# A change to a kernel

A Trainium2 kernel in Tile for eight cores. Each change is traced through the code before it is run; then its result is given, and at the end why.

## The inputs

From the reference program:

~~~python
kernel_name = 'mk_decoder_postln_d1_seqx_r2_06634d'
~~~

The reference program's inputs, by name, type and shape, before any split over the cores:

~~~text
x: bfloat16 [8, 512, 512]
ctx_2048: bfloat16 [8, 512, 1024]
mask_BxS2_fk1: bfloat16 [8, 512]
L0_attn_pos: bfloat16 [1023, 1, 512]
L0_attn_in_proj_weight: bfloat16 [1536, 512]
L0_attn_in_proj_bias: bfloat16 [1536]
L0_attn_pos_proj_weight: bfloat16 [512, 512]
L0_attn_pos_proj_bias: bfloat16 [512]
L0_attn_out_proj_weight: bfloat16 [512, 512]
L0_attn_out_proj_bias: bfloat16 [512]
L0_attn_r_w_bias: bfloat16 [16, 32]
L0_attn_r_r_bias: bfloat16 [16, 32]
L0_xattn_W_src: bfloat16 [1024, 1024]
L0_xattn_b_src: bfloat16 [1024]
L0_xattn_W_tgt: bfloat16 [512, 512]
L0_xattn_b_tgt: bfloat16 [512]
L0_xattn_W_out: bfloat16 [512, 1024]
L0_xattn_b_out: bfloat16 [512]
L0_ffn_w1: bfloat16 [2048, 512]
L0_ffn_b1: bfloat16 [2048]
L0_ffn_w2: bfloat16 [512, 2048]
L0_ffn_b2: bfloat16 [512]
~~~

## The kernel

This version passes the check below. Lines that stand in the diff are not repeated here, as marked.

~~~python
import numpy as np
import ml_dtypes
import concourse.bass as bass
from concourse import mybir
F32 = mybir.dt.float32
BF = mybir.dt.bfloat16
F16 = mybir.dt.float16
ALU = mybir.AluOpType
ACT = mybir.ActivationFunctionType
AX = mybir.AxisListType
ALL8 = ("core_a", "core_b", "hbm")
GROUPS = [list(range(8))]
def input_shard_spec():
    return {
        "x": (None, ALL8, None),
        "ctx_2048": (ALL8, None, None),
        "mask_BxS2_fk1": (ALL8, None),
        "L0_attn_pos_proj_bias": (ALL8,),
        "L0_attn_pos_proj_weight": (ALL8, None),
        "L0_attn_out_proj_weight": (ALL8, None),
        "L0_xattn_W_src": (ALL8, None),
        "L0_xattn_W_tgt": (ALL8, None),
        "L0_xattn_W_out": (ALL8, None),
        "L0_ffn_w1": (ALL8, None),
        "L0_ffn_w2": (None, ALL8),
    }
def _consts():
    bf = ml_dtypes.bfloat16
    ident = np.eye(128, dtype=np.float32).astype(bf)
    rel = np.zeros((128, 4, 4, 4, 8), np.float32)
    for hg in range(4):
        for h4 in range(4):
            for j in range(8):
                rel[hg * 32 + h4 * 8 + j, h4, hg, :, j] = 1.0
    ind = np.zeros((128, 128), np.float32)
    for q in range(128):
        ind[(q % 32) // 8, q] = 1.0
    neg = np.zeros((128, 16, 4, 8), np.float32)
    for p in range(4):
        neg[p] = -1e30
        neg[p, :, p, :] = 0.0
# ... lines 42 to 48 stand in the diff
    out = outs[0]
    c_ident, c_rest = _consts()
    d_ident = nc.inline_tensor(c_ident, name="c_ident")
    d_rest = nc.inline_tensor(c_rest, name="c_rest")
    from contextlib import ExitStack
    with ExitStack() as es:
# ... lines 55 to 66 stand in the diff
        natI = P.tile([128, 12, 512], BF, name="natI", tag="gA")
        wi = ins["L0_attn_in_proj_weight"]
        def load_i(c):
            nc.sync.dma_start(
                out=natI[:, 4 * c : 4 * c + 4, :],
                in_=wi[512 * c : 512 * c + 512, :].rearrange("(m p) e -> p m e", p=128),
            )
        for i in range(4):
            nc.scalar.dma_start(
                out=xn[:, i, :],
                in_=ins["x"][:, 16 * i : 16 * i + 16, :].rearrange("t s e -> s t e"),
            )
        load_i(0)
        brow = P.tile([64, 128], BF, name="brow")
        def bload(r0, n, src, eng=None):
            (eng or nc.sync).dma_start(out=brow[r0 : r0 + n, :], in_=src.rearrange("(c p) -> c p", p=128))
        bload(0, 8, ins["L0_attn_in_proj_bias"][0:1024], nc.scalar)
# ... lines 84 to 90 stand in the diff
        for k in range(2):
            nc.scalar.dma_start(
                out=brow[16:17, 64 * k : 64 * k + 64],
                in_=ins["L0_attn_pos_proj_bias"][:].rearrange("(o p) -> o p", o=1),
            )
        load_i(2)
        rows = P.tile([1, 4, 512], BF, name="rows")
        def rload(k, src, eng):
            eng.dma_start(out=rows[:, k, :], in_=src.rearrange("(o p) -> o p", o=1))
# ... lines 100 to 111 stand in the diff
        nc.sync.dma_start(out=natC[64:128, :], in_=ins["L0_xattn_W_tgt"][:, :])
        ctxn = P.tile([128, 4, 1024], BF, name="ctxn", tag="gC")
        nc.sync.dma_start(out=ctxn[:], in_=ins["ctx_2048"][0, :, :].rearrange("(i p) f -> p i f", p=128))
        natD = natW[:, 512:1024]
        nc.sync.dma_start(out=natD[0:64, :], in_=ins["L0_xattn_W_out"][:, 0:512])
        nc.sync.dma_start(out=natD[64:128, :], in_=ins["L0_xattn_W_out"][:, 512:1024])
        nat1 = natW[:, 1024:2048].rearrange("p (a e) -> p a e", a=2)
        nc.sync.dma_start(out=nat1, in_=ins["L0_ffn_w1"][:, :].rearrange("(a p) e -> p a e", p=128))
        nat2 = natW[:, 2048:3072].rearrange("p (d h) -> p d h", d=4)
        nc.sync.dma_start(out=nat2, in_=ins["L0_ffn_w2"][:, :].rearrange("(d p) h -> p d h", p=128))
        brow2 = P.tile([64, 128], BF, name="brow2")
        def bload2(r0, n, src):
            nc.sync.dma_start(out=brow2[r0 : r0 + n, :], in_=src.rearrange("(c p) -> c p", p=128))
        bload2(0, 4, ins["L0_xattn_b_src"][0:512])
        bload2(4, 4, ins["L0_xattn_b_tgt"][:])
        bload2(8, 16, ins["L0_ffn_b1"][:])
        bload2(24, 4, ins["mask_BxS2_fk1"][0, :])
        rload(1, ins["L0_attn_out_proj_bias"][:], nc.sync)
        rload(2, ins["L0_xattn_b_src"][512:1024], nc.sync)
        rload(3, ins["L0_xattn_b_out"][:], nc.sync)
        maskb = P.tile([128, 512], BF, name="maskb")
# ... lines 133 to 142 stand in the diff
        def evac(dst, src):
            flip[0] ^= 1
            if flip[0]:
# ... lines 146 to 156 stand in the diff
            return t
# ... lines 158 to 171 stand in the diff
        bqw = P.tile([128, 4], F32, name="bqw")
# ... lines 173 to 179 stand in the diff
        vS = P.tile([128, 4, 512], BF, name="vS", tag="t2")
        for m in range(4):
            ps = psb()
            for e in range(4):
                nc.tensor.matmul(ps[:], wI[:, e, 128 * m : 128 * m + 128], xT[:, e, :], start=(e == 0), stop=(e == 3))
            nc.scalar.activation(qT[:, m, :], ps[:], ACT.Identity, bias=bqw[:, m : m + 1])
            nc.vector.tensor_scalar(qrT[:, m, :], ps[:], bqr[:, m : m + 1], None, ALU.add)
        posT = P.tile([128, 4, 16], BF, name="posT")
        t = tp([posn[0:15, 128 * e : 128 * e + 128] for e in range(4)])
        nc.vector.tensor_copy(posT[:, :, 0:15], t[:, :, 0:15])
        sP = P.tile([128, 4, 2, 64], BF, name="sP")
        t = tp([natP[:, 128 * e : 128 * e + 128] for e in range(4)])
        nc.vector.tensor_copy(sP[:, :, 0, :], t[:, :, 0:64])
        nc.scalar.copy(sP[:, :, 1, :], t[:, :, 0:64])
        pps = PS.tile([128, 16], F32, name="pps", tag="ps")
        for e in range(4):
            nc.tensor.matmul(pps[:, 0:15], sP[:, e, :, :].rearrange("p a f -> p (a f)"), posT[:, e, 0:15], start=(e == 0), stop=(e == 3))
        pmine = P.tile([128, 16], BF, name="pmine")
# ... lines 198 to 203 stand in the diff
        sD = P.tile([128, 4, 128], BF, name="sD", tag="u3")
        s1 = P.tile([128, 4, 256], BF, name="s1", tag="u1")
        s2 = P.tile([128, 2, 512], F16, name="s2", tag="u2")
        wSrc = P.tile([128, 8, 8, 128], BF, name="wSrc", tag="gW")
        wO = P.tile([128, 8, 4, 64], BF, name="wO")
        wT = P.tile([128, 4, 8, 64], BF, name="wT")
# ... lines 210 to 215 stand in the diff
            ps = psb()
# ... lines 217 to 282 stand in the diff
                ALU.mult,
            )
        hps = psb("hps")
        hv = hps[:].rearrange("p (s t) -> p t s", t=8)
        for hg in range(4):
            qv = qrT[:, hg, :].rearrange("p (s t) -> p t s", t=8)
            for i in range(8):
                nc.tensor.matmul(
                    hv[32 * hg : 32 * hg + 32, i, :], pbd[:, i, hg, :, :].rearrange("p h j -> p (h j)"), qv[:, i, :], start=True, stop=True
                )
        hsb = P.tile([128, 512], BF, name="hsb")
        nc.vector.tensor_copy(hsb[:], hps[:])
# ... lines 295 to 335 stand in the diff
                    for j in range(4):
# ... lines 337 to 343 stand in the diff
                            tile_position=(32 * j, 32 * r),
                        )
# ... lines 346 to 352 stand in the diff
            nc.vector.bn_stats(st[:], r)
            mv = W4.tile([128, 2], F32, name="mv")
            nc.vector.bn_aggr(mv[:], st[:])
            rstd = W4.tile([128, 1], F32, name="rstd")
            ve = W4.tile([128, 1], F32, name="ve")
            nc.vector.tensor_scalar(ve[:], mv[:, 1:2], 1e-5, None, ALU.add)
            nc.gpsimd.tensor_tensor(rstd[:], ve[:], mhalf[:], ALU.pow)
            if act:
                nmr = W4.tile([128, 1], F32, name="nmr")
                nc.vector.scalar_tensor_tensor(nmr[:], mv[:, 0:1], -1.0, rstd[:], ALU.mult, ALU.mult)
                nc.scalar.activation(dst, r, ACT.Identity, bias=nmr[:], scale=rstd[:])
# ... lines 364 to 370 stand in the diff
            for e in range(4):
                nc.tensor.matmul(
                    ps[:, 128 * e : 128 * e + 128], xT[:, e, 128 * i : 128 * i + 128], ident[:],
                    start=False, stop=False, skip_group_check=True,
# ... lines 375 to 457 stand in the diff
            nc.tensor.matmul(ps[:], one1[:], rows[:, 3, :], start=True, stop=False, skip_group_check=True)
            for e in range(4):
                x1t = xA[:, e, 2 * i : 2 * i + 2, :].rearrange("p r f -> p (r f)")
                nc.tensor.matmul(ps[:], x1t, wD[:, :, e, 0:64], start=False, stop=False, skip_group_check=True)
                nc.tensor.matmul(ps[:, 128 * e : 128 * e + 128], x1t, ident[:], start=False, stop=False, skip_group_check=True)
            for e in range(4):
                nc.tensor.matmul(ps[:], updT[:, e, 128 * i : 128 * i + 128], wD[:, :, e, 64:128], start=False, stop=(e == 3), skip_group_check=True)
            layernorm(ps[:], x2[:, i, :], act=True)
            t = tp([x2[:, i, 128 * e : 128 * e + 128] for e in range(4)])
            evac(x2T[:, :, 128 * i : 128 * i + 128], t[:])
        b1a = P.tile([128, 16], F32, name="b1a")
        nc.vector.tensor_scalar(b1a[:], bU[:, 8:24], 256.0, None, ALU.mult)
        b1b = P.tile([128, 16], F32, name="b1b")
        nc.vector.tensor_scalar(b1b[:], bU[:, 8:24], 2.0**28, None, ALU.mult)
# ... lines 472 to 490 stand in the diff
                    nc.tensor.matmul(ps[:], hq[:, c, 128 * i : 128 * i + 128], w2[:, c // 2, c % 2, :], start=(c == 0), stop=(c == 15))
                o16 = W4.tile([128, 512], F16, name="o16", tag="h0")
                nc.vector.scalar_tensor_tensor(o16[:], ps[:], 2.0**-16, b2q[:], ALU.mult, ALU.add)
                r3 = W4.tile([128, 512], F32, name="r3", tag="f0")
                nc.vector.tensor_tensor(r3[:], o16[:], x2[:, i, :], ALU.add)
                x3 = P.tile([128, 512], BF, name=f"x3_{i}", tag=f"u{i}")
                layernorm(r3[:], x3[:])
                fin = P.tile([128, 8, 512], BF, name=f"fin{i}", tag=("gA", "gB", "gC", "gD")[i])
                with tc.collective(replica_groups=GROUPS, shared_outs=[fin[:]], sems=1) as cc:
                    inc = cc.remote_dma_broadcast_einops(fin[:], x3[:], remote_sem=cc.sems[0], repeat="R p f -> S p R f")
                    cc.wait_inc(cc.sems[0], inc, acquire=[fin[:]])
                nc.sync.dma_start(out=out[:, 128 * i : 128 * i + 128, :].rearrange("r p f -> p r f"), in_=fin[:])
~~~

## The check

Each version is built for the chip and then run in the instruction-level simulator with its race detector on. The run must end, and the outputs must be finite and agree with the reference within bounds. A version can fail by a data race, a semaphore race, a deadlock, NaN or inf, wrong values, a read of memory that it has not written, or a refusal by the build. The simulator fills memory that was never written with NaN and refuses most reads of bytes that still belong to an earlier tile. Tile gives a tile its slot at its first write; tiles of one tag take their slots in the order in which the code first writes them, while other ready work may be reordered; a deadlock over slots is found when the kernel is built. The race detector takes semaphore waits and drains, with what follows from them, as order. Queue order serves between TensorE's matmuls and transposes, except in the row-tile case below; on another engine it does not order a compute instruction's write after an earlier compute instruction's read, whatever the distance. It also counts as data races, when nothing orders them, two engines on one PSUM bank and 32-partition quadrant, reads included; two matmuls from different row tiles of one tiling mode into one bank and quadrant; and two Pool instructions in which different Q7 cores both read or both write the same 16 partitions, the cores being counted from each operand's start partition. A wait on an engine's compute instruction covers its earlier compute instructions. Most reads of SBUF or PSUM bytes last written under another tensor's name are refused, padding included.

## Change 1, to the kernel above

~~~diff
--- before.py
+++ after.py
@@ -42,7 +42,11 @@
     bm = np.zeros((128, 32), np.float32)
     for h4 in range(4):
         bm[32 * h4 : 32 * h4 + 32, 8 * h4 : 8 * h4 + 8] = 1.0
-    rest = np.concatenate([ind, bm, rel.reshape(128, 512), neg.reshape(128, 512)], axis=1)
+    bo = np.zeros((128, 4, 8), np.float32)
+    for m in range(4):
+        bo[0:64, m, 2 * m] = 1.0
+        bo[64:128, m, 2 * m + 1] = 1.0
+    rest = np.concatenate([ind, bm, rel.reshape(128, 512), neg.reshape(128, 512), bo.reshape(128, 32)], axis=1)
     return ident, rest.astype(bf)
 def kernel(tc, ins, outs):
     nc = tc.nc
@@ -55,12 +59,13 @@
         P = es.enter_context(tc.sbuf_pool(name="persist", bufs=1))
         W2 = es.enter_context(tc.sbuf_pool(name="work2", bufs=2))
         W4 = es.enter_context(tc.sbuf_pool(name="work4", bufs=4))
-        PS = es.enter_context(tc.psum_pool(name="ps", bufs=4))
-        PB = es.enter_context(tc.psum_pool(name="pb", bufs=4))
+        PS = es.enter_context(tc.psum_pool(name="ps", bufs=3))
+        PB = es.enter_context(tc.psum_pool(name="pb", bufs=2))
+        PT = es.enter_context(tc.psum_pool(name="pt", bufs=1))
         def psb(name="ps"):
             return PS.tile([128, 512], F32, name=name, tag="ps")
-        def psc(name="sc"):
-            return PB.tile([128, 512], F32, name=name, tag="sc")
+        def psc(name="st", dt=F32):
+            return PB.tile([128, 2, 512], dt, name=name, tag="st")
         ident = P.tile([128, 128], BF, name="ident")
         nc.sync.dma_start(out=ident[:], in_=d_ident[:, :])
         xn = P.tile([128, 4, 512], BF, name="xn", tag="t5")
@@ -84,7 +89,7 @@
         bload(8, 4, ins["L0_attn_r_w_bias"][:, :].rearrange("h d -> (h d)"), nc.scalar)
         bload(12, 4, ins["L0_attn_r_r_bias"][:, :].rearrange("h d -> (h d)"), nc.scalar)
         load_i(1)
-        natP = P.tile([64, 512], BF, name="natP")
+        natP = P.tile([64, 512], BF, name="natP", tag="np")
         nc.sync.dma_start(out=natP[:], in_=ins["L0_attn_pos_proj_weight"][:, :])
         posn = P.tile([16, 512], BF, name="posn")
         nc.sync.dma_start(out=posn[0:15, :], in_=ins["L0_attn_pos"][0:15, :, :].rearrange("r o e -> r (o e)"))
@@ -100,12 +105,13 @@
         rload(0, ins["L0_attn_in_proj_bias"][1024:1536], nc.scalar)
         natS = P.tile([128, 1024], BF, name="natS", tag="u4")
         nc.sync.dma_start(out=natS[:], in_=ins["L0_xattn_W_src"][:, :])
-        crest = P.tile([128, 1184], BF, name="crest")
+        crest = P.tile([128, 1216], BF, name="crest")
         nc.sync.dma_start(out=crest[:], in_=d_rest[:, :])
         cind = crest[:, 0:128]
         cbm = crest[:, 128:160]
         crel = crest[:, 160:672].rearrange("p (r c) -> p r c", r=4)
         cneg = crest[:, 672:1184]
+        cbo = crest[:, 1184:1216].rearrange("p (m h) -> p m h", m=4)
         natW = P.tile([128, 3072], BF, name="natW", tag="t6")
         natC = natW[:, 0:512]
         nc.sync.dma_start(out=natC[0:64, :], in_=ins["L0_attn_out_proj_weight"][:, :])
@@ -133,10 +139,12 @@
         nc.sync.dma_start(out=maskb[:], in_=ins["mask_BxS2_fk1"][0, :].partition_broadcast(128))
         b2b = P.tile([128, 512], BF, name="b2b")
         nc.sync.dma_start(out=b2b[:], in_=ins["L0_ffn_b2"][:].partition_broadcast(128))
-        b2q = P.tile([128, 512], F16, name="b2q")
+        b2q = P.tile([128, 512], F16, name="b2q", tag="np")
         nc.gpsimd.tensor_copy(b2q[:], b2b[:])
         one1 = P.tile([1, 128], BF, name="one1")
         nc.vector.memset(one1[:], 1.0)
+        one8 = P.tile([8, 1], BF, name="one8")
+        nc.vector.memset(one8[:], 1.0)
         mhalf = P.tile([128, 1], F32, name="mhalf")
         nc.vector.memset(mhalf[:], -0.5)
         flip = [0]
@@ -146,11 +154,11 @@
                 nc.vector.tensor_copy(dst, src)
             else:
                 nc.scalar.copy(dst, src)
-        def tp(blocks, pool=None):
-            if pool is None:
-                t = PS.tile([128, len(blocks), 128], BF, name="tp", tag="ps")
+        def tp(blocks, wide=False):
+            if wide:
+                t = PB.tile([128, len(blocks), 128], BF, name="tpw", tag="st")
             else:
-                t = PB.tile([128, len(blocks), 128], BF, name="tpb", tag="sc")
+                t = PT.tile([128, len(blocks), 128], BF, name="tp", tag="tp")
             for k, b in enumerate(blocks):
                 n = b.shape[0]
                 nc.tensor.transpose(t[:, k, 0:n], b, ident[0:n, 0:n])
@@ -158,14 +166,14 @@
         wI = P.tile([128, 4, 1536], BF, name="wI", tag="gB")
         xT = P.tile([128, 4, 512], BF, name="xT")
         def in_t(m):
-            t = tp([natI[:, m, 128 * e : 128 * e + 128] for e in range(4)], PB if m % 2 else None)
+            t = tp([natI[:, m, 128 * e : 128 * e + 128] for e in range(4)], m % 3 > 0)
             evac(wI[:, :, 128 * m : 128 * m + 128], t[:])
         for i in range(4):
-            t = tp([xn[:, i, 128 * e : 128 * e + 128] for e in range(4)], PB if i % 2 else None)
+            t = tp([xn[:, i, 128 * e : 128 * e + 128] for e in range(4)], i % 3 > 0)
             evac(xT[:, :, 128 * i : 128 * i + 128], t[:])
         for m in range(4):
             in_t(m)
-        bt_ps = PS.tile([128, 17], BF, name="bt_ps", tag="ps")
+        bt_ps = PT.tile([128, 17], BF, name="bt_ps", tag="tp")
         nc.tensor.transpose(bt_ps[:, 0:17], brow[0:17, :], ident[0:17, 0:17])
         bT = P.tile([128, 17], F32, name="bT")
         nc.vector.tensor_copy(bT[:], bt_ps[:])
@@ -173,7 +181,7 @@
         nc.vector.tensor_tensor(bqw[:], bT[:, 0:4], bT[:, 8:12], ALU.add)
         bqr = P.tile([128, 4], F32, name="bqr")
         nc.vector.tensor_tensor(bqr[:], bT[:, 0:4], bT[:, 12:16], ALU.add)
-        qq = P.tile([128, 2, 4, 512], BF, name="qq")
+        qq = P.tile([128, 2, 4, 512], BF, name="qq", tag="qq")
         qT = qq[:, 0, :, :]
         qrT = qq[:, 1, :, :]
         kT = P.tile([128, 4, 512], BF, name="kT", tag="t1")
@@ -198,6 +206,9 @@
         nc.vector.memset(pmine[:], 0.0)
         nc.vector.tensor_scalar(pmine[:, 0:15], pps[:, 0:15], bT[:, 16:17], None, ALU.add)
         pall = P.tile([128, 8, 16], BF, name="pall")
+        with tc.collective(replica_groups=GROUPS, shared_outs=[pall[:]], sems=1) as cc:
+            inc = cc.remote_dma_broadcast_einops(pall[:], pmine[:], remote_sem=cc.sems[0], repeat="R p f -> S p R f")
+            cc.wait_inc(cc.sems[0], inc, acquire=[pall[:]])
         sSrc = P.tile([128, 8, 128], BF, name="sSrc", tag="u0")
         sO = P.tile([128, 4, 64], BF, name="sO")
         sT = P.tile([128, 4, 64], BF, name="sT")
@@ -210,6 +221,9 @@
         wD = P.tile([128, 8, 4, 128], BF, name="wD")
         w1 = P.tile([128, 8, 4, 256], BF, name="w1")
         w2 = P.tile([128, 8, 2, 512], F16, name="w2")
+        t = tp([natS[:, 128 * f : 128 * f + 128] for f in range(8)], True)
+        nc.vector.tensor_copy(sSrc[:, 0:4, :], t[:, 0:4, :])
+        nc.scalar.copy(sSrc[:, 4:8, :], t[:, 4:8, :])
         for m in range(4, 8):
             in_t(m)
         for m in range(4):
@@ -217,66 +231,13 @@
             for e in range(4):
                 nc.tensor.matmul(ps[:], wI[:, e, 512 + 128 * m : 512 + 128 * m + 128], xT[:, e, :], start=(e == 0), stop=(e == 3))
             nc.scalar.activation(kT[:, m, :], ps[:], ACT.Identity, bias=bT[:, 4 + m : 5 + m])
-        t = tp([natS[:, 128 * f : 128 * f + 128] for f in range(8)])
-        nc.vector.tensor_copy(sSrc[:, 0:4, :], t[:, 0:4, :])
-        nc.scalar.copy(sSrc[:, 4:8, :], t[:, 4:8, :])
-        t = tp([natC[:, 128 * f : 128 * f + 128] for f in range(4)] + [natD[:, 128 * f : 128 * f + 128] for f in range(4)])
-        nc.vector.tensor_copy(sO[:], t[:, 0:4, 0:64])
-        nc.vector.tensor_copy(sT[:], t[:, 0:4, 64:128])
-        nc.scalar.copy(sD[:], t[:, 4:8, :])
-        t = tp([nat1[:, a, 128 * e : 128 * e + 128] for e in range(4) for a in range(2)])
-        nc.vector.tensor_copy(s1[:].rearrange("p e (a f) -> p (e a) f", a=2)[:, 0:4, :], t[:, 0:4, :])
-        nc.scalar.copy(s1[:].rearrange("p e (a f) -> p (e a) f", a=2)[:, 4:8, :], t[:, 4:8, :])
-        n2 = natW[:, 2048:3072]
-        m2 = P.tile([128, 1024], F32, name="m2", tag="t3")
-        ss2 = P.tile([128, 1024], F32, name="ss2", tag="t4")
-        q2 = P.tile([128, 4, 256], F16, name="q2", tag="t5")
-        nc.vector.scalar_tensor_tensor(ss2[:], n2, -1.0, n2, ALU.mult, ALU.max)
-        nc.vector.tensor_scalar(m2[:], ss2[:], 1.5 * 2.0**-6, 2.0**28, ALU.max, ALU.mult)
-        nc.vector.scalar_tensor_tensor(ss2[:], n2, 256.0, m2[:], ALU.mult, ALU.add)
-        nc.vector.tensor_tensor(q2[:].rearrange("p d h -> p (d h)"), m2[:], ss2[:], ALU.subtract)
-        ident16 = P.tile([128, 128], F16, name="ident16")
-        nc.vector.tensor_copy(ident16[:], ident[:])
-        t = PS.tile([128, 8, 128], F16, name="tp2", tag="ps")
-        for a in range(2):
-            for d in range(4):
-                nc.tensor.transpose(t[:, a * 4 + d, :], q2[:, d, 128 * a : 128 * a + 128], ident16[:])
-        nc.vector.tensor_copy(s2[:, 0, :], t[:, 0:4, :].rearrange("p a b -> p (a b)"))
-        nc.scalar.copy(s2[:, 1, :], t[:, 4:8, :].rearrange("p a b -> p (a b)"))
-        with tc.collective(
-            replica_groups=GROUPS,
-            shared_outs=[pall[:], wSrc[:], wO[:], wT[:], wD[:], w1[:], w2[:]],
-            sems=7,
-        ) as cc:
-            sends = [
-                (pall, pmine, "R p f -> S p R f"),
-                (wSrc, sSrc, "R p e f -> S p R e f"),
-                (wO, sO, "R p e f -> S p R e f"),
-                (wT, sT, "R p e f -> S p e R f"),
-                (wD, sD, "R p e f -> S p R e f"),
-                (w1, s1, "R p e f -> S p R e f"),
-                (w2, s2, "R p e f -> S p R e f"),
-            ]
-            incs = []
-            for k, (d, s, pat) in enumerate(sends):
-                incs.append(cc.remote_dma_broadcast_einops(d[:], s[:], remote_sem=cc.sems[k], repeat=pat))
-            for k, (d, s, pat) in enumerate(sends):
-                cc.wait_inc(cc.sems[k], incs[k], acquire=[d[:]])
-        for m in range(8, 12):
-            in_t(m)
-        for i in range(4):
-            ps = psb()
-            nc.tensor.matmul(ps[:], one1[:], rows[:, 0, :], start=True, stop=False)
-            for e in range(4):
-                nc.tensor.matmul(ps[:], xT[:, e, 128 * i : 128 * i + 128], wI[:, e, 1024:1536], start=False, stop=(e == 3))
-            evac(vS[:, i, :], ps[:])
         psb15 = P.tile([128, 4, 15], BF, name="psb15")
         pbd = P.tile([128, 8, 4, 4, 8], BF, name="pbd")
         pav = pall[:].rearrange("p (g a) f -> p g a f", a=2)
         for a in range(2):
             nc.vector.tensor_copy(psb15[64 * a : 64 * a + 64, :, :], pav[64 * a : 64 * a + 64, :, a, 0:15])
         for i in range(8):
-            nc.gpsimd.tensor_tensor(
+            nc.vector.tensor_tensor(
                 pbd[:, i, :, :, :],
                 psb15[:, :, 7 - i : 15 - i].unsqueeze(2).to_broadcast([128, 4, 4, 8]),
                 cbm.rearrange("p (h j) -> p h j", h=4).unsqueeze(1).to_broadcast([128, 4, 4, 8]),
@@ -295,41 +256,132 @@
         ctxT = P.tile([128, 4, 512], BF, name="ctxT", tag="t3")
         scale1 = float(1.0 / np.sqrt(32.0))
         pT = P.tile([128, 4, 512], BF, name="pT", tag="t4")
-        for r in range(4):
-            sp = psc("sps")
-            nc.tensor.matmul(sp[:], cind, cneg, start=True, stop=False, skip_group_check=True)
-            for i in range(4):
-                nc.tensor.matmul(
-                    sp[:, 128 * i : 128 * i + 128], hsb[:, 128 * i : 128 * i + 128], crel[:, r, :],
-                    start=False, stop=False, skip_group_check=True,
-                )
-            for i in range(4):
-                for hg in range(4):
-                    for j in range(4):
-                        tok = slice(128 * i + 32 * j, 128 * i + 32 * j + 32)
-                        co = 128 * i + 32 * hg
-                        nc.tensor.matmul(
-                            sp[32 * j : 32 * j + 32, co : co + 32],
-                            qT[32 * r : 32 * r + 32, hg, tok], kT[32 * r : 32 * r + 32, hg, tok],
-                            start=False, stop=True, skip_group_check=True,
-                            tile_position=(32 * r, 32 * j),
-                        )
-            s3 = sp[:].rearrange("p (g k) -> p g k", k=32)
-            mx = W2.tile([128, 16], F32, name="mx")
-            nc.vector.tensor_reduce(mx[:], s3, AX.X, ALU.max)
-            d = W4.tile([128, 16, 32], F32, name="dsub", tag="f0")
-            nc.vector.tensor_tensor(d[:], s3, mx[:].unsqueeze(2).to_broadcast([128, 16, 32]), ALU.subtract)
-            ex = W2.tile([128, 16, 32], F32, name="ex", tag="ex")
-            nc.scalar.activation(ex[:], d[:], ACT.Exp, scale=scale1)
-            sm = W2.tile([128, 16], F32, name="sm")
-            nc.vector.tensor_reduce(sm[:], ex[:], AX.X, ALU.add)
-            rs = W2.tile([128, 16], F32, name="rs")
-            nc.vector.reciprocal(rs[:], sm[:])
-            pn = W4.tile([128, 16, 32], BF, name="pn", tag="h0")
-            eng = nc.gpsimd if r < 3 else nc.vector
-            eng.tensor_tensor(pn[:], ex[:], rs[:].unsqueeze(2).to_broadcast([128, 16, 32]), ALU.mult)
-            nc.vector.transpose(pT[:, r, :], pn[:].rearrange("p g k -> p (g k)"))
-        ops = [psc("ops") for _ in range(4)]
+        for rr in range(2):
+            st = psc("sps")
+            for r in (2 * rr, 2 * rr + 1):
+                sp = st[:, r % 2, :]
+                nc.tensor.matmul(sp, cind, cneg, start=True, stop=False, skip_group_check=True)
+                for i in range(4):
+                    nc.tensor.matmul(
+                        sp[:, 128 * i : 128 * i + 128], hsb[:, 128 * i : 128 * i + 128], crel[:, r, :],
+                        start=False, stop=False, skip_group_check=True,
+                    )
+                for i in range(4):
+                    for hg in range(4):
+                        for j in range(4):
+                            tok = slice(128 * i + 32 * j, 128 * i + 32 * j + 32)
+                            co = 128 * i + 32 * hg
+                            nc.tensor.matmul(
+                                sp[32 * j : 32 * j + 32, co : co + 32],
+                                qT[32 * r : 32 * r + 32, hg, tok], kT[32 * r : 32 * r + 32, hg, tok],
+                                start=False, stop=True, skip_group_check=True,
+                                tile_position=(32 * r, 32 * j),
+                            )
+                s3 = sp.rearrange("p (g k) -> p g k", k=32)
+                mx = W2.tile([128, 16], F32, name="mx")
+                nc.vector.tensor_reduce(mx[:], s3, AX.X, ALU.max)
+                d = W4.tile([128, 16, 32], F32, name="dsub", tag="f0")
+                nc.vector.tensor_tensor(d[:], s3, mx[:].unsqueeze(2).to_broadcast([128, 16, 32]), ALU.subtract)
+                ex = W2.tile([128, 16, 32], F32, name="ex", tag="ex")
+                nc.scalar.activation(ex[:], d[:], ACT.Exp, scale=scale1)
+                sm = W2.tile([128, 16], F32, name="sm")
+                nc.vector.tensor_reduce(sm[:], ex[:], AX.X, ALU.add)
+                rs = W2.tile([128, 16], F32, name="rs")
+                nc.vector.reciprocal(rs[:], sm[:])
+                pn = W4.tile([128, 16, 32], BF, name="pn", tag="h0")
+                eng = nc.gpsimd if r < 2 else nc.vector
+                eng.tensor_tensor(pn[:], ex[:], rs[:].unsqueeze(2).to_broadcast([128, 16, 32]), ALU.mult)
+                nc.vector.transpose(pT[:, r, :], pn[:].rearrange("p g k -> p (g k)"))
+        for m in range(8, 12):
+            in_t(m)
+        for i in range(4):
+            ps = psb()
+            nc.tensor.matmul(ps[:], one1[:], rows[:, 0, :], start=True, stop=False)
+            for e in range(4):
+                nc.tensor.matmul(ps[:], xT[:, e, 128 * i : 128 * i + 128], wI[:, e, 1024:1536], start=False, stop=(e == 3))
+            evac(vS[:, i, :], ps[:])
+        t = tp([natC[:, 128 * f : 128 * f + 128] for f in range(4)] + [natD[:, 128 * f : 128 * f + 128] for f in range(4)], True)
+        nc.vector.tensor_copy(sO[:], t[:, 0:4, 0:64])
+        nc.vector.tensor_copy(sT[:], t[:, 0:4, 64:128])
+        nc.scalar.copy(sD[:], t[:, 4:8, :])
+        t = tp([nat1[:, a, 128 * e : 128 * e + 128] for e in range(4) for a in range(2)])
+        nc.vector.tensor_copy(s1[:].rearrange("p e (a f) -> p (e a) f", a=2)[:, 0:4, :], t[:, 0:4, :])
+        nc.scalar.copy(s1[:].rearrange("p e (a f) -> p (e a) f", a=2)[:, 4:8, :], t[:, 4:8, :])
+        n2 = natW[:, 2048:3072]
+        m2 = P.tile([128, 1024], F32, name="m2", tag="KT")
+        ss2 = P.tile([128, 1024], F32, name="ss2", tag="xA")
+        q2 = P.tile([128, 4, 256], F16, name="q2", tag="t5")
+        nc.vector.scalar_tensor_tensor(ss2[:], n2, -1.0, n2, ALU.mult, ALU.max)
+        nc.vector.tensor_scalar(m2[:], ss2[:], 1.5 * 2.0**-6, 2.0**28, ALU.max, ALU.mult)
+        nc.vector.scalar_tensor_tensor(ss2[:], n2, 256.0, m2[:], ALU.mult, ALU.add)
+        nc.vector.tensor_tensor(q2[:].rearrange("p d h -> p (d h)"), m2[:], ss2[:], ALU.subtract)
+        ident16 = P.tile([128, 128], F16, name="ident16")
+        nc.vector.tensor_copy(ident16[:], ident[:])
+        t = PB.tile([128, 8, 128], F16, name="tp2", tag="st")
+        for a in range(2):
+            for d in range(4):
+                nc.tensor.transpose(t[:, a * 4 + d, :], q2[:, d, 128 * a : 128 * a + 128], ident16[:])
+        nc.vector.tensor_copy(s2[:, 0, :], t[:, 0:4, :].rearrange("p a b -> p (a b)"))
+        nc.scalar.copy(s2[:, 1, :], t[:, 4:8, :].rearrange("p a b -> p (a b)"))
+        with tc.collective(
+            replica_groups=GROUPS,
+            shared_outs=[wSrc[:], wO[:], wT[:], wD[:], w1[:], w2[:]],
+            sems=6,
+        ) as cc:
+            sends = [
+                (wSrc, sSrc, "R p e f -> S p R e f"),
+                (wO, sO, "R p e f -> S p R e f"),
+                (wT, sT, "R p e f -> S p e R f"),
+                (wD, sD, "R p e f -> S p R e f"),
+                (w1, s1, "R p e f -> S p R e f"),
+                (w2, s2, "R p e f -> S p R e f"),
+            ]
+            incs = []
+            for k, (d, s, pat) in enumerate(sends):
+                incs.append(cc.remote_dma_broadcast_einops(d[:], s[:], remote_sem=cc.sems[k], repeat=pat))
+            for k, (d, s, pat) in enumerate(sends):
+                cc.wait_inc(cc.sems[k], incs[k], acquire=[d[:]])
+        bt2 = PT.tile([128, 28], BF, name="bt2", tag="tp")
+        nc.tensor.transpose(bt2[:], brow2[0:28, :], ident[0:28, 0:28])
+        bU = P.tile([128, 28], F32, name="bU")
+        nc.vector.tensor_copy(bU[:], bt2[:])
+        maskp = bU[:, 24:28]
+        cT = P.tile([128, 8, 512], BF, name="cT", tag="gD")
+        for i in range(4):
+            t = tp([ctxn[:, i, 128 * f : 128 * f + 128] for f in range(8)])
+            nc.vector.tensor_copy(cT[:, 0:4, 128 * i : 128 * i + 128], t[:, 0:4, :])
+            nc.scalar.copy(cT[:, 4:8, 128 * i : 128 * i + 128], t[:, 4:8, :])
+        KT = P.tile([128, 4, 512], BF, name="KT", tag="KT")
+        for m in range(4):
+            ps = psb()
+            for f in range(8):
+                nc.tensor.matmul(ps[:], wSrc[:, m, f, :], cT[:, f, :], start=(f == 0), stop=(f == 7))
+            nc.vector.scalar_tensor_tensor(KT[:, m, :], ps[:], bU[:, m : m + 1], maskb[:], ALU.add, ALU.mult)
+        negm = P.tile([128, 512], BF, name="negm")
+        nc.vector.tensor_scalar(negm[:], maskb[:], 0.0, -1e30, ALU.is_equal, ALU.mult)
+        V = P.tile([128, 4, 8, 65], BF, name="V")
+        nc.vector.tensor_scalar(
+            V[:, :, :, 64], maskp.unsqueeze(2).to_broadcast([128, 4, 8]), 0.0, None, ALU.not_equal
+        )
+        def v_proj(i):
+            ps = psb()
+            nc.tensor.matmul(ps[:], one1[:], rows[:, 2, :], start=True, stop=False)
+            for f in range(8):
+                nc.tensor.matmul(ps[:], cT[:, f, 128 * i : 128 * i + 128], wSrc[:, 4:8, f, :], start=False, stop=(f == 7))
+            nc.scalar.activation(
+                V[:, i, :, 0:64], ps[:].rearrange("p (h d) -> p h d", h=8), ACT.Copy, scale=maskp[:, i : i + 1]
+            )
+        def head_norms(t, name):
+            nps = psb()
+            for m in range(4):
+                sq = W4.tile([128, 512], BF, name="sq", tag="h0")
+                nc.gpsimd.tensor_tensor(sq[:], t[:, m, :], t[:, m, :], ALU.mult)
+                nc.tensor.matmul(nps[0:8, :], cbo[:, m, :], sq[:], start=(m == 0), stop=(m == 3))
+            mxn = P.tile([8, 1], F32, name=name)
+            nc.vector.tensor_reduce(mxn[:], nps[0:8, :], AX.X, ALU.max)
+            return mxn
+        nk = head_norms(KT, "nk")
+        ops = [psc("ops") for _ in range(2)]
         for r in range(4):
             for i in range(4):
                 for hg in range(4):
@@ -337,7 +389,7 @@
                         co = 128 * i + 32 * hg
                         ho = 128 * hg + 32 * r
                         nc.tensor.matmul(
-                            ops[j][32 * r : 32 * r + 32, co : co + 32],
+                            ops[j // 2][32 * r : 32 * r + 32, j % 2, co : co + 32],
                             vS[32 * j : 32 * j + 32, i, ho : ho + 32],
                             pT[32 * j : 32 * j + 32, r, co : co + 32],
                             start=True, stop=True, skip_group_check=True,
@@ -346,7 +398,7 @@
         for j in range(4):
             evac(
                 ctxT[:].rearrange("p g (i j q) -> p j i g q", i=4, j=4)[:, j, :, :, :],
-                ops[j][:].rearrange("p (i g q) -> p i g q", i=4, g=4),
+                ops[j // 2][:, j % 2, :].rearrange("p (i g q) -> p i g q", i=4, g=4),
             )
         def layernorm(r, dst, act=False):
             st = W4.tile([128, 6], F32, name="st")
@@ -364,7 +416,7 @@
             else:
                 nc.vector.tensor_scalar(dst, r, mv[:, 0:1], rstd[:], ALU.subtract, ALU.mult)
         sA = P.tile([128, 8, 4, 64], BF, name="sA", tag="t5")
-        xA = P.tile([128, 4, 8, 64], BF, name="xA")
+        xA = P.tile([128, 4, 8, 64], BF, name="xA", tag="xA")
         for i in range(4):
             ps = psb()
             nc.tensor.matmul(ps[:], one1[:], rows[:, 1, :], start=True, stop=False, skip_group_check=True)
@@ -375,83 +427,107 @@
                 )
             for e in range(4):
                 nc.tensor.matmul(ps[:], ctxT[:, e, 128 * i : 128 * i + 128], wO[:, :, e, :], start=False, stop=(e == 3), skip_group_check=True)
+            if i:
+                v_proj(i - 1)
             x1 = W4.tile([128, 512], BF, name="x1", tag="h0")
             layernorm(ps[:], x1[:], act=(i % 2 == 1))
-            t = tp([x1[:, 128 * e : 128 * e + 128] for e in range(4)])
+            t = tp([x1[:, 128 * e : 128 * e + 128] for e in range(4)], True)
             evac(
                 sA[:, :, :, 16 * i : 16 * i + 16],
                 t[:].rearrange("p e (s t) -> p t e s", t=8),
             )
+        v_proj(3)
         with tc.collective(replica_groups=GROUPS, shared_outs=[xA[:]], sems=1) as cc:
             inc = cc.remote_dma_broadcast_einops(xA[:], sA[:], remote_sem=cc.sems[0], rearrange="R p S e f -> S p e R f")
             cc.wait_inc(cc.sems[0], inc, acquire=[xA[:]])
-        bt2 = PS.tile([128, 28], BF, name="bt2", tag="ps")
-        nc.tensor.transpose(bt2[:], brow2[0:28, :], ident[0:28, 0:28])
-        bU = P.tile([128, 28], F32, name="bU")
-        nc.vector.tensor_copy(bU[:], bt2[:])
-        maskp = bU[:, 24:28]
-        cT = P.tile([128, 8, 512], BF, name="cT", tag="gD")
-        for i in range(4):
-            t = tp([ctxn[:, i, 128 * f : 128 * f + 128] for f in range(8)])
-            nc.vector.tensor_copy(cT[:, 0:4, 128 * i : 128 * i + 128], t[:, 0:4, :])
-            nc.scalar.copy(cT[:, 4:8, 128 * i : 128 * i + 128], t[:, 4:8, :])
-        KT = P.tile([128, 4, 512], BF, name="KT")
-        for m in range(4):
-            ps = psb()
-            for f in range(8):
-                nc.tensor.matmul(ps[:], wSrc[:, m, f, :], cT[:, f, :], start=(f == 0), stop=(f == 7))
-            nc.vector.scalar_tensor_tensor(KT[:, m, :], ps[:], bU[:, m : m + 1], maskb[:], ALU.add, ALU.mult)
-        V = P.tile([128, 4, 512], BF, name="V")
-        for i in range(4):
-            ps = psb()
-            nc.tensor.matmul(ps[:], one1[:], rows[:, 2, :], start=True, stop=False)
-            for f in range(8):
-                nc.tensor.matmul(ps[:], cT[:, f, 128 * i : 128 * i + 128], wSrc[:, 4:8, f, :], start=False, stop=(f == 7))
-            nc.scalar.activation(V[:, i, :], ps[:], ACT.Copy, scale=maskp[:, i : i + 1])
-        negm = P.tile([128, 512], BF, name="negm")
-        nc.vector.tensor_scalar(negm[:], maskb[:], 0.0, -1e30, ALU.is_equal, ALU.mult)
         QT = P.tile([128, 4, 512], BF, name="QT", tag="t6")
         for m in range(4):
             ps = psb()
             for e in range(4):
                 nc.tensor.matmul(ps[:], wT[:, e, 2 * m : 2 * m + 2, :].rearrange("p r f -> p (r f)"), xA[:, e, :, :], start=(e == 0), stop=(e == 3))
             nc.vector.scalar_tensor_tensor(QT[:, m, :], ps[:], bU[:, 4 + m : 5 + m], maskb[:], ALU.add, ALU.mult)
+        nq = head_norms(QT, "nq")
+        okh = P.tile([8, 1], BF, name="okh")
+        pr = P.tile([8, 1], F32, name="pr")
+        nc.vector.tensor_tensor(pr[:], nq[:], nk[:], ALU.mult)
+        nc.vector.tensor_scalar(okh[:], pr[:], 230400.0, None, ALU.is_le)
+        okp = psb("okp")
+        nc.tensor.matmul(okp[0:1, 0:1], okh[:], one8[:], start=True, stop=True)
+        oki = P.tile([1, 1], mybir.dt.int32, name="oki")
+        nc.vector.tensor_copy(oki[:], okp[0:1, 0:1])
         upd = P.tile([128, 4, 512], BF, name="upd", tag="t2")
+        for half in range(2):
+            for m in range(4):
+                pts = []
+                for kk in range(2):
+                    st = psc()
+                    for k in range(2):
+                        kt = 2 * kk + k
+                        for a in range(2):
+                            hp = slice(64 * a, 64 * a + 64)
+                            nc.tensor.matmul(
+                                st[:, a, 256 * k : 256 * k + 256], KT[hp, m, 128 * kt : 128 * kt + 128],
+                                QT[hp, m, 256 * half : 256 * half + 256], start=True, stop=True, skip_group_check=True,
+                            )
+                    pt = W4.tile([128, 2, 2, 256], BF, name="pt", tag="pt")
+                    nc.scalar.activation(pt[:].rearrange("p a k q -> p a (k q)"), st[:], ACT.Exp, scale=0.125)
+                    pts.append(pt)
+                av = PS.tile([128, 2, 2, 65], F32, name="av", tag="ps")
+                first = True
+                for kt in range(4):
+                    for a in range(2):
+                        for q in range(2):
+                            nc.tensor.matmul(
+                                av[:, a, q, :], pts[kt // 2][:, a, kt % 2, 128 * q : 128 * q + 128], V[:, kt, 2 * m + a, :],
+                                start=first, stop=(kt == 3), skip_group_check=True,
+                            )
+                            first = False
+                rs = W2.tile([128, 2, 2], F32, name="rs2")
+                nc.vector.reciprocal(rs[:], av[:, :, :, 64])
+                nc.vector.tensor_tensor(
+                    upd[:, 2 * half : 2 * half + 2, 128 * m : 128 * m + 128].rearrange("p q (a d) -> p a q d", a=2),
+                    av[:, :, :, 0:64], rs[:].unsqueeze(3).to_broadcast([128, 2, 2, 64]), ALU.mult,
+                )
+        okr = nc.values_load(oki[0:1, 0:1], min_val=0, max_val=8)
+        with tc.If(okr < 8):
+            for i in range(4):
+                ups = psb("ups")
+                sums = W2.tile([128, 8], F32, name="sums")
+                for hh in range(4):
+                    ss = psc()
+                    pes = []
+                    for a in range(2):
+                        h = 2 * hh + a
+                        hp = slice(64 * a, 64 * a + 64)
+                        nc.tensor.matmul(ss[:, a, :], QT[hp, hh, 128 * i : 128 * i + 128], KT[hp, hh, :], start=True, stop=True)
+                        sm_ = W4.tile([128, 512], F32, name="smask", tag="f0")
+                        nmx = W4.tile([128, 1], F32, name="nmx")
+                        nc.vector.tensor_tensor_reduce(
+                            sm_[:], ss[:, a, :], negm[:], -0.125, 3e38, ALU.add, ALU.min, nmx[:]
+                        )
+                        pe = W4.tile([128, 512], BF, name="pe", tag="h0")
+                        nc.scalar.activation(pe[:], sm_[:], ACT.Exp, bias=nmx[:], scale=-1.0, accum_out=sums[:, h : h + 1])
+                        pes.append(pe)
+                    t = tp([pe[:, 128 * k : 128 * k + 128] for pe in pes for k in range(4)])
+                    pet = W4.tile([128, 8, 128], BF, name="pet", tag="pt")
+                    evac(pet[:], t[:])
+                    for a in range(2):
+                        h = 2 * hh + a
+                        for k in range(4):
+                            nc.tensor.matmul(
+                                ups[:, 64 * h : 64 * h + 64], pet[:, 4 * a + k, :], V[:, k, h, 0:64],
+                                start=(k == 0), stop=(k == 3), skip_group_check=True,
+                            )
+                rs = W2.tile([128, 8], F32, name="rs3")
+                nc.vector.reciprocal(rs[:], sums[:])
+                nc.vector.tensor_tensor(
+                    upd[:, i, :].rearrange("p (h d) -> p h d", h=8), ups[:].rearrange("p (h d) -> p h d", h=8),
+                    rs[:].unsqueeze(2).to_broadcast([128, 8, 64]), ALU.mult,
+                )
         updT = P.tile([128, 4, 512], BF, name="updT", tag="t1")
         x2 = P.tile([128, 4, 512], BF, name="x2", tag="t3")
         x2T = P.tile([128, 4, 512], BF, name="x2T", tag="t4")
         for i in range(4):
-            ups = psb("ups")
-            sums = W2.tile([128, 8], F32, name="sums")
-            for hh in range(4):
-                pes = []
-                for h in (2 * hh, 2 * hh + 1):
-                    hp = slice(64 * (h % 2), 64 * (h % 2) + 64)
-                    ps = psc()
-                    nc.tensor.matmul(ps[:], QT[hp, hh, 128 * i : 128 * i + 128], KT[hp, hh, :], start=True, stop=True)
-                    sm_ = W4.tile([128, 512], F32, name="smask", tag="f0")
-                    nmx = W4.tile([128, 1], F32, name="nmx")
-                    nc.vector.tensor_tensor_reduce(
-                        sm_[:], ps[:], negm[:], -0.125, 3e38, ALU.add, ALU.min, nmx[:]
-                    )
-                    pe = W4.tile([128, 512], BF, name="pe")
-                    nc.scalar.activation(pe[:], sm_[:], ACT.Exp, bias=nmx[:], scale=-1.0, accum_out=sums[:, h : h + 1])
-                    pes.append(pe)
-                t = tp([pe[:, 128 * k : 128 * k + 128] for pe in pes for k in range(4)])
-                pet = W2.tile([128, 8, 128], BF, name="pet")
-                evac(pet[:], t[:])
-                for h in (2 * hh, 2 * hh + 1):
-                    for k in range(4):
-                        nc.tensor.matmul(
-                            ups[:, 64 * h : 64 * h + 64], pet[:, 4 * (h % 2) + k, :], V[:, k, 64 * h : 64 * h + 64],
-                            start=(k == 0), stop=(k == 3), skip_group_check=True,
-                        )
-            rs = W2.tile([128, 8], F32, name="rs2")
-            nc.vector.reciprocal(rs[:], sums[:])
-            nc.vector.tensor_tensor(
-                upd[:, i, :].rearrange("p (h d) -> p h d", h=8), ups[:].rearrange("p (h d) -> p h d", h=8),
-                rs[:].unsqueeze(2).to_broadcast([128, 8, 64]), ALU.mult,
-            )
             t = tp([upd[:, i, 128 * e : 128 * e + 128] for e in range(4)])
             evac(updT[:, :, 128 * i : 128 * i + 128], t[:])
             ps = psb()
@@ -472,19 +548,25 @@
         hq = P.tile([128, 16, 512], F16, name="hq", tag="gW")
         for half in range(2):
             tk = slice(256 * half, 256 * half + 256)
-            for c2 in range(8):
-                ps = PB.tile([128, 2, 256], F32, name="f1", tag="sc")
-                ra = W4.tile([128, 2, 256], F32, name="ra", tag="f0")
-                rb = W2.tile([128, 2, 256], F32, name="rb", tag="ex")
-                for a in range(2):
-                    c = 2 * c2 + a
+            for c4 in range(4):
+                st = psc("f1")
+                ra = P.tile([128, 2, 512], F32, name=f"ra{c4}", tag=("t5", "t6")[c4 % 2])
+                rb = P.tile([128, 2, 512], F32, name=f"rb{c4}", tag=("qq", "KT")[c4 % 2])
+                for b in range(4):
+                    c = 4 * c4 + b
+                    sl = (slice(None), b // 2, slice(256 * (b % 2), 256 * (b % 2) + 256))
                     for e in range(4):
-                        nc.tensor.matmul(ps[:, a, :], w1[:, c2, e, 128 * a : 128 * a + 128], x2T[:, e, tk], start=(e == 0), stop=(e == 3))
-                    nc.scalar.activation(ra[:, a, :], ps[:, a, :], ACT.Relu, bias=b1a[:, c : c + 1], scale=256.0)
-                    nc.scalar.activation(rb[:, a, :], ps[:, a, :], ACT.Relu, bias=b1b[:, c : c + 1], scale=2.0**28)
-                sb = W4.tile([128, 2, 256], F32, name="sb", tag="f0")
-                nc.vector.scalar_tensor_tensor(sb[:], rb[:], 2.0**22, ra[:], ALU.max, ALU.add)
-                nc.vector.scalar_tensor_tensor(hq[:, 2 * c2 : 2 * c2 + 2, tk], rb[:], 2.0**22, sb[:], ALU.max, ALU.subtract)
+                        nc.tensor.matmul(
+                            st[sl], w1[:, c // 2, e, 128 * (c % 2) : 128 * (c % 2) + 128], x2T[:, e, tk],
+                            start=(e == 0), stop=(e == 3), skip_group_check=True,
+                        )
+                    nc.scalar.activation(ra[sl], st[sl], ACT.Relu, bias=b1a[:, c : c + 1], scale=256.0)
+                    nc.scalar.activation(rb[sl], st[sl], ACT.Relu, bias=b1b[:, c : c + 1], scale=2.0**28)
+                nc.vector.scalar_tensor_tensor(ra[:], rb[:], 2.0**22, ra[:], ALU.max, ALU.add)
+                nc.vector.scalar_tensor_tensor(
+                    hq[:, 4 * c4 : 4 * c4 + 4, tk], rb[:].rearrange("p a (b t) -> p (a b) t", b=2), 2.0**22,
+                    ra[:].rearrange("p a (b t) -> p (a b) t", b=2), ALU.max, ALU.subtract,
+                )
             for i in (2 * half, 2 * half + 1):
                 ps = psb()
                 for c in range(16):
~~~

### Trace

1. The diff, in order.
 - `bo` adds 32 columns to `rest`; `crest` grows to 1216 columns with view `cbo`.
 - PSUM pools become PS 3, PB 2 (tiles of two banks, tag "st"), PT 1 (tag "tp").
 - `natP` and `b2q` share tag "np"; `one8` is new.
 - `tp` picks PT or PB; `qq` gets a tag.
 - `pall` has its own collective; the weight collective has 6 semaphores and comes later.
 - `pbd` moves from Pool to VectorE.
 - Self-attention scores use two banks per tile; `ops` becomes two tiles.
 - `m2`/`ss2` take tags "KT"/"xA"; the context projections move earlier; `V` gains a 65th column; `head_norms` is new.
 - Cross-attention becomes exp without max, with the old path under `tc.If(okr < 8)`.
 - FFN1 works on 4 chunks at a time, with `ra`/`rb` in tags t5, t6, qq, KT.

2. Constants. 128+32+512+512+32 = 1216, and `crest[:, 1184:1216]` is the tail. In `bo[0:64, m, 2 * m]`, partitions 0-63 of chunk m go to head 2m and 64-127 to 2m+1. `KT[hp, m, ...]` uses the same halves, so the layout agrees.

3. PSUM space. PS holds 3 × 2 KiB, PB holds 2 × [2,512] fp32 = 2 × 4 KiB, and PT holds 2 KiB. That is 3+4+1 = 8 banks. The largest `tp` is 8×128 bf16 = 2 KiB; `av` is 2·2·65·4 = 1040 B. Everything fits.

4. SBUF space. Gone are `pe` (4×1024), `pet` (2×2048) and one of `natP`/`b2q` (1024). Added are `pt` 4×2048, 64 B in `V`, 64 B in `crest` and a few small tiles of 32 B. The sum is lower than before. Shared tags match in size: `m2`, `KT`, `rb` are 4096 B; `ss2`, `xA` 4096 B; `ra` 4096 B in t5 (4096) and t6 (6144); `rb0` fits in qq (8192).

5. Does tag "np" deadlock? `b2q` is written by `nc.gpsimd.tensor_copy(b2q[:], b2b[:])`, which stands before `tp([natP[...]])`. With one slot, that copy must be held until the natP transposes end. Those need `natP`, `ident` and PT, none of which depends on `b2q`. `b2q` is first read at `o16`, near the end. Other ready work may pass the held copy, so there is no cycle.

6. Do the other tags cycle? t5: `xn`, `q2`, `sA`, `ra0`, `ra2`; each one's last reader precedes the next first write in code (`q2` is read by tp2, `sA` by the broadcast). t6: `natW`, `QT`, `ra1`, `ra3`; `QT` is last read inside the If. KT: `m2`, `KT`, `rb1`, `rb3`. xA: `ss2`, then `xA`; `shared_outs=[xA[:]]` declares the remote destination, as `fin` does on reused gA. No backward use appears.

7. PB slots. The order is sps0, sps1, the natC/natD tile, tp2, ops0, ops1, then the x1 transposes. `ops` needs both slots live at once: j=0 writes ops[0], j=2 writes ops[1], and earlier tiles wait only on their own readers. The evacuations release both, so the queue drains.

8. Self-attention banks. For rr=0, r=0 writes `st[:, 0, :]` and r=1 `st[:, 1, :]`; the last pair is r=2 and r=3. Each bank sees one 32-row tile r. For `ops`, row tile j writes `ops[j // 2][..., j % 2, ...]`: j=0..3 give four banks. The Trainium skill's page on PSUM says different row tiles must not share a bank and quadrant at the same time; here they do not.

9. `pbd` on VectorE: inputs `psb15` and `cbm` both start at partition 0, the output is [128,4,4,8], and all are in SBUF. The neighbouring VectorE copies write `psb15` in halves; Tile tracks that read after write. Legal.

10. Are `bU`, `maskp`, `V` and `KT` written before use? `bt2` now precedes `KT` and `V`. `V[:, :, :, 64]` takes mask != 0; `v_proj(0..2)` run at i=1..3 and `v_proj(3)` after the loop, before `av`. All 4×8×65 elements are covered.

11. `head_norms`: Pool squares `t[:, m, :]` from SBUF, four live `sq` in tag h0. The four matmuls into `nps[0:8, :]` accumulate with start at m=0. VectorE reads only rows 0-7, which were written. `okp[0:1, 0:1]` is a K=8 product of `okh` and `one8`, both [8,1] bf16; it equals 8 when all heads pass. `oki` is int32 in SBUF, so the load sees 0..8.

12. Fast scores. At half=0, m=0, kk=0: k=0, a=0 writes bank 0 columns 0:256 from partitions 0-63; a=1 writes bank 1 from 64-127; k=1 fills 256:512. Each bank sees one 64-row tile, and the start of k=1 clears bits but not data. At kk=1, kt=2 and 3. The exp reads both banks into `pt` as [a, k, q]. `pts[kt // 2][:, a, kt % 2, ...]` matches.

13. Does `av` lose a partial sum? One bank holds four groups over kt. `start=first` is true only at kt=0, a=0, q=0. That clears the whole bank, and the other three first writes find their bits clear and overwrite. Later kt add. This is the first-matmul-only idiom on disjoint columns that the PSUM page states; a start for each group would have broken it. All four kt=0 and kt=1 matmuls hang on the same `pts[0]`, so nothing printed makes a sibling ready earlier than the first.

14. Are the values those of the old path? Masked keys give score 0 and exp 1, yet their `V` row and 65th column are 0, so they drop out. The guard 230400 = 480² bounds |score|/8 by 60, so exp lies within 1e-26 to 1e26, safe in bf16 and fp32. A batch with every key masked would divide by zero; the mask values are not printed, and nothing shows such a batch. Scores beyond the guard reach the If, though an exp past 88 would give inf first. Queries come from layernorm, which makes that unlikely. Output mapping: query block 2·half+q, columns 128m+64a. Right.

15. The If. `upd` is fully written before it and rewritten inside; `sums`, `ups`, `pet` and `pe` stay local to it. `V[:, k, h, 0:64]` fits the new layout. No collective sits inside, so cores may branch differently. `ss[:, a, :]` again keeps one row tile per bank.

16. FFN1. b=0..3 map to bank b//2, columns 256·(b%2); c4=3, b=3 gives c=15. ScalarE reads b=0 while b=1 writes the same bank; Tile orders engines within one tile's bank. `ra` updated in place uses equal addresses, so each element is read before it is replaced. The merge "p (a b) t" has step 256 throughout and gives chunk 4c4+2a+b. `max(rb) - ra` keeps the old rounding.

17. Weighing. Steps 3, 5, 8, 13 and 16 were the places for a slot, bank or accumulation fault, and each closes. The riskiest new access is the four-group accumulation into one `av` bank, closed by `start=first` with `first = False` after the first matmul. What remains is the range of the inputs and how the builder handles `values_load` and the If. The forecast is a pass.

Verdict before the run: it passes the check (chance of passing: 77 in 100).

### Result

The version passed the check.

## Why change 1 passed

A near version deadlocked:

~~~text
concourse.bass_interp.DeadlockException: Deadlock detected!
Tile ss2_812 (needed by I-814, InstTensorScalarPtr from kernel.py::314) is waiting for a slot of tag 't4' of pool 'persist' (bufs=1); all of that tag's slots are held by pT_405.
If the tiles on a line above must be live at the same time, raise bufs= for their tag or give some of them another tag.
Core 0, ins I-815, InstTensorScalarPtr from kernel.py::315 deadlocked waiting for instruction I-814, InstTensorScalarPtr from kernel.py::314 to complete in instruction I-815
[cut]
~~~

From that version to this one:

~~~diff
--- before.py
+++ after.py
@@ -309,6 +309,6 @@
         nc.scalar.copy(s1[:].rearrange("p e (a f) -> p (e a) f", a=2)[:, 4:8, :], t[:, 4:8, :])
         n2 = natW[:, 2048:3072]
-        m2 = P.tile([128, 1024], F32, name="m2", tag="t3")
-        ss2 = P.tile([128, 1024], F32, name="ss2", tag="t4")
+        m2 = P.tile([128, 1024], F32, name="m2", tag="KT")
+        ss2 = P.tile([128, 1024], F32, name="ss2", tag="xA")
         q2 = P.tile([128, 4, 256], F16, name="q2", tag="t5")
         nc.vector.scalar_tensor_tensor(ss2[:], n2, -1.0, n2, ALU.mult, ALU.max)
@@ -417,5 +417,5 @@
                 nc.vector.tensor_scalar(dst, r, mv[:, 0:1], rstd[:], ALU.subtract, ALU.mult)
         sA = P.tile([128, 8, 4, 64], BF, name="sA", tag="t5")
-        xA = P.tile([128, 4, 8, 64], BF, name="xA")
+        xA = P.tile([128, 4, 8, 64], BF, name="xA", tag="xA")
         for i in range(4):
             ps = psb()
~~~

The easiest place to break was the slot of `ss2`. The near version gave it `tag="t4"`, the tag of `pT`, in a pool with `bufs=1`. `pT` is written by `nc.vector.transpose(pT[:, r, :], ...)` before the weight block, and its readers, the `ops` matmuls, stand after it. The message names this half: `ss2_812` waits for tag 't4', held by `pT_405`; I-815 waits for I-814.

The other half is likely, since the message is cut. `ops` takes tag "st" after `tp2`, and tiles of one tag are first written in code order. `tp2` transposes `q2`, which is computed from `ss2` and `m2`. So `ss2` waits for `pT`'s readers, they for `tp2`, and `tp2` for `ss2`. That rule comes from the check's text, the blockage from the message.

Now `tag="xA"` and `tag="KT"` put `ss2` and `m2` before tiles written only later: `xA` by the later broadcast, `KT` by the projection. `ss2[:]` and `m2[:]` are last read by the `q2` subtraction, so both slots come free. All four tiles are 4096 B.

In the kernel before change 1 this block stood ahead of the scores, so `ss2` held t4 first and `pT` followed. The near version would never reach a chip.

The trace in hindsight. Step 6 decided it, listing "KT: `m2`, `KT`" and "xA: `ss2`, then `xA`", but it never weighed `pT`.

Step 7 is false twice. "The order is sps0, sps1, the natC/natD tile": `m % 3 > 0` sends `in_t` 8, 10 and 11 to "st" in between. "earlier tiles wait only on their own readers": `tp2` also waits for `q2`, hence for `ss2` and `m2`, the link that likely closed the near version's cycle.

Step 14 is false in "1e-26 to 1e26": exp(60) is about 1.1e26 and exp(-60) about 8.8e-27, still safe in fp32 and bf16. Its batch with every key masked and its unlikely large scores rest on unprinted inputs; the pass shows only that neither spoiled the output on the tested inputs. The pass also settles step 5 at the build and step 13 in the simulator.

Step 17 is false in its list: "Steps 3, 5, 8, 13 and 16 were the places for a slot, bank or accumulation fault" leaves out steps 6 and 7, where the near version's slot fault lay.

To carry over. When a block that writes scratch tiles is moved past the first write of a tile sharing their one-slot tag, check whether that tile's last readers wait, through another tag's first-write order, on the moved block itself.
